# A change to a kernel

A Trainium2 kernel in raw Bass. Each change is traced through the code before it is run; then its result is given, and at the end why.

## The inputs

From the reference program:

~~~python
kernel_name = 'mk_gnn_ffn_d1_gnn_r8_0d09bc'
_drawn_inputs = setup_inputs
def setup_inputs(seed: int=0):
    np.random.seed(seed)
    _w = jnp.asarray
    def _rec_inputs():
        import jax
        import jax.numpy as jnp
        _gk = jax.random.key(seed)
        x = -0.000125 + 0.9999 * jax.random.normal(jax.random.fold_in(_gk, 1), (8192, 512), jnp.float32)
        src = jax.random.randint(jax.random.fold_in(_gk, 2), (131072,), 0, 8192, jnp.int32)
        dst = jax.random.randint(jax.random.fold_in(_gk, 3), (131072,), 0, 8192, jnp.int32)
        _o = jnp.argsort(dst, stable=True)
        src = src[_o]
        dst = dst[_o]
        edge_weight = jax.random.uniform(jax.random.fold_in(_gk, 12), (131072,), jnp.float32, 0.0, 0.999998)
        return (x, src, dst, edge_weight)
    x, src, dst, edge_weight = _rec_inputs()
    def _L0_gnn_setup():
        import jax, jax.numpy as jnp
        import numpy as np
        N_NODES = 8192
        N_EDGES = 65536
        FEAT_DIM = 512
        EMBED_DIM = 512
        key = jax.random.key(seed)
        k1, k2, k3, k4, k5 = jax.random.split(key, 5)
        x = jax.random.normal(k1, (N_NODES, FEAT_DIM), dtype=jnp.float32)
        limit = float(np.sqrt(6.0 / (EMBED_DIM + FEAT_DIM)))
        weight = jax.random.uniform(k2, (EMBED_DIM, FEAT_DIM), dtype=jnp.float32, minval=-limit, maxval=limit)
        row = jax.random.randint(k3, (N_EDGES,), 0, N_NODES, dtype=jnp.int64)
        col = jax.random.randint(k4, (N_EDGES,), 0, N_NODES, dtype=jnp.int64)
        vals = jax.random.uniform(k5, (N_EDGES,), dtype=jnp.float32)
        return {'x': x, 'weight': weight, 'row': row, 'col': col, 'vals': vals}
    _L0_gnn_all = _L0_gnn_setup()
    _L0_gnn_in = {k: v for k, v in _L0_gnn_all.items() if k in ('weight',)}
    del _L0_gnn_all
    def _L0_ffn_setup():
        import jax, jax.numpy as jnp
        import numpy as np
        MARK_AX = 0
        OP_MUL = 1
        OPCODE_BASE = 2
        ALU_LO, ALU_HI = (64, 80)
        AX_CARRY_LO, AX_CARRY_HI = (96, 112)
        OUTPUT_LO, OUTPUT_HI = (128, 144)
        NIB_A, NIB_B, RESULT, OP_START = (0, 1, 2, 3)
        GE_DIM = 160
        N_POS = 8
        N_LAYERS = 7
        OPCODE = 27
        def _decode_nibble(x16):
            return jnp.argmax(x16 > 0.5, axis=-1).astype(x16.dtype)
        key = jax.random.key(seed)
        k1, k2, k3 = jax.random.split(key, 3)
        x_bd = jax.random.uniform(k1, (4, 1024, 512), dtype=jnp.float32)
        W = jax.random.normal(k2, (N_LAYERS, GE_DIM, GE_DIM), dtype=jnp.float32) * 0.05
        b = jax.random.normal(k3, (N_LAYERS, GE_DIM), dtype=jnp.float32) * 0.01
        return {'x_bd': x_bd, 'W': W, 'b': b}
    _L0_ffn_all = _L0_ffn_setup()
    _L0_ffn_in = {k: v for k, v in _L0_ffn_all.items() if k in ('W', 'b')}
    del _L0_ffn_all
    return {'x': x, 'src': src, 'dst': dst, 'edge_weight': edge_weight, 'L0_gnn_weight': _L0_gnn_in['weight'], 'L0_ffn_W': _L0_ffn_in['W'], 'L0_ffn_b': _L0_ffn_in['b']}
def setup_inputs(seed=0):
    import zlib
    import numpy as np
    out = dict(_drawn_inputs(seed))
    spreads = {}
    factors = {}
    for name, (base, spread) in spreads.items():
        noise = np.random.default_rng([zlib.crc32(name.encode()), seed]).standard_normal(out[name].shape)
        drawn = base * np.exp(spread * noise) if base else spread * noise
        out[name] = jnp.asarray(drawn.astype(out[name].dtype))
    for name, factor in factors.items():
        out[name] = (out[name] * factor).astype(out[name].dtype)
    return out
~~~

## The kernel

This version passes the check below. Parts that the changes do not touch are left out, as marked.

~~~python
from contextlib import ExitStack
from itertools import chain, islice
import concourse.bass as bass
from concourse import mybir
F32 = mybir.dt.float32
I32 = mybir.dt.int32
I16 = mybir.dt.int16
BF16 = mybir.dt.bfloat16
ALU = mybir.AluOpType
ACT = mybir.ActivationFunctionType
AX_X = mybir.AxisListType.X
def gnn_ffn(nc, x, src, dst, edge_weight, gnn_w, ffn_w, ffn_b, x_blocks, out):
    P = 128
    N, D = x.shape
    E = src.shape[0]
    T = N // P
    KD = D // P
    PARTS = 4
    NC = E // (P * PARTS)
    NS = NC + T - 1
    NSP = NC + T
    AHEAD = 8
    MORE = 2 * AHEAD
    CH = PARTS * NC
# ... lines 25 to 31 stand in the diff
    XS = 8
    FILLED = 44
    SR = 8
    AGG = 4
    TURN_SLOTS = 6
    FFN_AT = STAGED_PARTS * NC + 64
    LOADS = 16
    FIRST_LOADS = 4
    LT = T // LOADS
    LAST_STEPS = 40
    L, G = ffn_w.shape[0], ffn_w.shape[1]
    GH = G // 2
# ... lines 44 to 46 left out
    QT = T // QUARTERS
    GS = 216
    PASSES = -(-QT * P // GS)
# ... lines 50 to 56 stand in the diff
    IN_A, IN_B, IN_OP, RESULT = 0, 1, 3 + 27, 2
    NIB0, OUT0 = 64, 128
# ... lines 59 to 61 left out
    def sort_slots():
        yield "pack", 0, 0
        for k in range(1, QB + 1):
            if k > 7:
                yield "turn", k, 0
# ... lines 67 to 73 stand in the diff
            if 7 < k < QB:
                yield "turn", k, 1
                for _ in range(TURN_SLOTS):
                    yield "rest", k, 1
# ... lines 78 to 83 left out
        for what in ("maxima", "counts", "rows"):
            yield what + " summed", 0, 0
            for _ in range(TURN_SLOTS):
                yield "rest", 0, 0
            yield what, 0, 0
    TURNS = 2 * (QB - 7) - 1
    SORT_SLOTS = list(sort_slots())
# ... lines 91 to 120 stand in the diff
    LAST = (PARTS - 1) * NS
    TURN_LAYER = [LAST + 20 + 20 * l for l in range(L - 2)]
    READ_LAYER = [at + 10 for at in TURN_LAYER]
    PREPARE = [LAST + NC + (h + 1) * QT for h in range(QUARTERS - 1)]
    RANK = [PREPARE[0] + 12, PREPARE[1] + 14]
    PLACE = [at + 14 for at in RANK]
    FIRST_HOTS = PLACE[0] + 1
# ... lines 128 to 135 stand in the diff
            return {"keys": 1.0, "weights": 0.9, "turned": 0.9, "flip": 0.4, "rest": 0.5}.get(what, 0.7)
        found = [0] * (PARTS * NS)
        for part in range(1, PARTS):
            shares = [share(what) for g, (what, _, _) in left if g == part]
            first, end = max(0, (part - 1) * NS - LAST_STEPS), part * NS - LAST_STEPS
            room, at = (end - first) / sum(shares), 0.0
# ... lines 142 to 146 left out
    with ctx:
        def sb(name, shape, dt=F32):
            return ctx.enter_context(nc.sbuf_tensor(name, shape, dt))
        def sem(name):
            return ctx.enter_context(nc.semaphore(name))
        h_dram = nc.dram_tensor("h_rows", [N, D], F32, kind="Internal").ap()
        EARLY = 2 * LH * 2 * GP + 4 * GP + 4 * 2 * GS
        AT_S = RING * D
        AT_EARLY = AT_S + SR * P
        AT_IOTA = AT_EARLY + EARLY
# ... lines 157 to 159 left out
        REGION = AT_TAB + NSP + NC + T
        rows = sb("rows", [P, T * D + REGION])
        x1 = rows[:, 0:T * D].rearrange("p (t f) -> p t f", f=D)
        region = rows[:, T * D:T * D + REGION]
        summed_dram = nc.dram_tensor("summed_rows", [(T - KEPT) * P, D], F32, kind="Internal").ap()
        def carver(start, end):
            at = [start]
            def carve(n, dt=F32):
                at[0] += n
                assert at[0] <= end, (at[0], end)
# ... lines 170 to 181 stand in the diff
        wide_ring = rows[:, KEPT * D:T * D + AT_S].rearrange("p (s f) -> p s f", s=WIDE)
        ring = region[:, 0:AT_S].rearrange("p (s f) -> p s f", s=RING)
        def ring_of(g):
            return (wide_ring, WIDE) if g < STAGED_PARTS else (ring, RING)
        spread = region[:, AT_S:AT_EARLY].rearrange("p (s n) -> p s n", s=SR)
        carve = carver(AT_EARLY, AT_IOTA)
# ... lines 188 to 199 left out
        carve = carver(AT_DATA, AT_SORT)
        parts = [(carve(NC, I32), carve(NC), carve(NC)) for _ in range(PARTS)]
        dst_i, src_f, weight = ([part[i] for part in parts] for i in range(3))
        carve = carver(AT_SORT, AT_TAB)
        keys = [carve(NC), carve(NC)]
# ... lines 205 to 209 left out
        carve = carver(AT_TAB, REGION)
# ... lines 211 to 213 left out
        carve = carver(0, AT_EARLY)
# ... lines 215 to 222 left out
        carve = carver(AT_SORT, AT_TAB)
# ... lines 224 to 226 left out
        carve = carver(AT_DATA, AT_DATA + 3 * (PARTS - 1) * NC)
# ... lines 228 to 248 left out
        ident = sb("ident", [P, P])
        before = sb("before", [P, P])
        ones = sb("ones", [P, P])
        part_i = sb("part_i", [P, 1], I32)
# ... lines 253 to 263 stand in the diff
        eps = sb("eps", [P, 1])
        x_sum = sb("x_sum", [P, T])
        x_sq = sb("x_sq", [P, T])
        x_neg = sb("x_neg", [P, T])
# ... lines 268 to 272 left out
        bias = sb("bias", [GP, 2, L - 1])
        fw_out = sb("fw_out", [GP, 2])
        b_out = sb("b_out", [1, 1])
        psum = ctx.enter_context(nc.psum_tensor("psum", [P, 8 * D], F32))
# ... lines 277 to 283 stand in the diff
            return bank(5 + 2 * (h % 2))[0:PIECES, 0:GS]
        spread_bank, out_bank = bank(6)[:, 0:GS], bank(4)[0:1, 0:2 * GS]
        def turned_layer(l):
            return bank(5 + l % 2)[0:GH, 0:2 * G]
        turned_keys = bank(KEY_BANK)[:, 0:NC]
        turned_weights = bank(WEIGHT_BANK)[:, 0:NC]
        counted = bank(WEIGHT_BANK)[:, NC:NC + T + 1]
        s_w = sem("w_loaded")
        s_edge = [[sem(f"{what}_loaded{g}") for what in ("src", "dst", "weight")] for g in range(PARTS)]
        s_x = [sem(f"x_loaded{i}") for i in range(LOADS)]
        s_const = sem("constants")
        s_v = sem("vector_steps")
# ... lines 296 to 303 stand in the diff
        s_tab = sem("parts_tabled")
        s_sum, s_wmean, s_wc = sem("row_sums"), sem("w_means"), sem("w_centred")
        s_wtr, s_wev = sem("w_transposed"), sem("w_evacuated")
        s_mean = sem("x_means_known")
# ... lines 308 to 314 stand in the diff
        s_free = sem("slots_free")
        s_fill = sem("late_rows_filled")
# ... lines 317 to 352 left out
        block = ctx.enter_context(nc.Block())
# ... lines 354 to 358 left out
        def ranges(g, i):
            first, last = max(0, i - NC + 1), min(T - 1, i)
            return ({"min_val": g * T + 1 + first, "max_val": g * T + 1 + last},
                    {"min_val": g * NC + 1 + i - last, "max_val": g * NC + 1 + i - first})
        def not_below_zero(eng, loaded, wanted):
            for of, to in zip(loaded, wanted):
                eng.reg_alu(to, of, 0, ALU.max)
# ... lines 366 to 382 stand in the diff
        def _(sp):
            def load_edges(g):
                for to, given, done_by in zip((src_f[g].bitcast(I32), dst_i[g], weight[g]), (src, dst, edge_weight), s_edge[g]):
                    sp.dma_start(to, given.rearrange("(g p t) -> g p t", g=PARTS, p=P)[g]).then_inc(done_by, 16)
# ... lines 387 to 390 left out
            def load_pair(b):
                if b >= XS // 2:
                    sp.wait_ge(s_mm, 2 * b - XS + 2)
                elif 2 * b >= XS - KD:
                    sp.wait_ge(s_wtr, KD)
# ... lines 396 to 406 left out
            to_fill = iter(range(FILLED, T, 2))
            more_x, more_edges = iter(range(FIRST_LOADS, LOADS)), iter(range(1, PARTS))
            for n in range(T):
                if n >= FILLED:
                    sp.wait_ge(s_fill, 16 * ((n - FILLED) // 2 + 1))
                sp.wait_ge(s_hev, n + 1)
                sp.dma_start(h_dram[n * P:(n + 1) * P, :], h_out[:, n % 4, :]).then_inc(s_hst[n % 4], 16)
                if n % 2:
                    if n // 2 + XS // 2 < T // 2:
                        load_pair(n // 2 + XS // 2)
                    late = next(to_fill, None) if n >= 2 * (LOADS - FIRST_LOADS) else None
                    if late is not None:
                        sp.dma_start(h_dram[late * P:(late + 2) * P, :], x[late * P:(late + 2) * P, :]).then_inc(s_fill, 16)
                    continue
                i = next(more_x, None)
                if i is not None:
                    load_x(i)
                    continue
                g = next(more_edges, None)
                if g is not None:
                    load_edges(g)
            def load_ffn():
                sp.wait_ge(s_fz, 3)
                for k in range(OUTS):
                    sp.wait_ge(s_summed[k], 16 * len(range(k, STAGED_PARTS * (T - KEPT), OUTS)))
# ... lines 432 to 459 left out
            late = OUT0 + 32
            def store_hots(h):
                for k, (first, n) in enumerate(HOT_TILES):
                    if first // QT == h:
                        sp.wait_ge(s_hot, k + 1)
                        sp.dma_start(out_v[:, first:first + n, OUT0:late], x1[:, first:first + n, OUT0:late]).then_inc(s_out, 16)
            for h in range(QUARTERS):
                t = slice(h * QT, (h + 1) * QT)
                sp.wait_ge(s_y, (h + 1) * QT)
                sp.dma_start(out_v[:, t, late:D], x1[:, t, late:D]).then_inc(s_out, 16)
# ... lines 470 to 476 left out
            with sp.If_ne(go, 0):
                sp.wait_ge(r_added, 1)
                for h in range(QUARTERS):
                    t = slice(h * QT, (h + 1) * QT)
                    sp.dma_start(out_v[:, t, OUT0:late], x1[:, t, OUT0:late]).then_inc(r_out, 16)
# ... lines 482 to 484 left out
        def _(pool):
            pool.iota(iota_p[:, :], [[1, P]], base=0, channel_multiplier=0,
                      allow_small_or_imprecise_dtypes=True).then_inc(s_const, 1)
            pool.iota(part_i[:, :], [[0, 1]], base=0, channel_multiplier=1).then_inc(s_const, 1)
# ... lines 489 to 492 left out
            pool.affine_select(out=ident[:, :], in_=ones[:, :], compare_op=ALU.is_equal, fill=0.0, base=0,
                               pattern=[[1, P]], channel_multiplier=-1).then_inc(s_const, 1)
            pool.affine_select(out=before[:, :], in_=ones[:, :], compare_op=ALU.is_gt, fill=0.0, base=0,
# ... lines 496 to 501 stand in the diff
            def slot_free(c):
                g, i = divmod(c, NC)
                if held[0] != c // MORE:
                    pool.wait_ge(s_tab, g + 1)
                    pool.reg_load(ends, chunk_end[row_of(g), i // MORE * MORE:(i // MORE + 1) * MORE])
                    held[0] = c // MORE
                not_below_zero(pool, ends[i % MORE:i % MORE + 1], [ended])
                pool.wait_ge(s_done, ended)
# ... lines 510 to 516 stand in the diff
                    pool.sem_inc(s_near, 1)
            for c in range(CH):
                g, i = divmod(c, NC)
                into, n_slots = ring_of(g)
                at = WIDE - n_slots + (c + 1) % n_slots
                if at in holds:
                    slot_free(holds[at])
                holds[at] = c
                if c >= RING:
                    pool.wait_ge(s_gat[c % RING], 16 * (c // RING))
                if i == 0:
                    pool.wait_ge(s_index, g + 1)
# ... lines 529 to 535 stand in the diff
                        pool.wait_ge(s_hst[u], 16 * (T // 4))
                pool.indirect_dma_start(
# ... lines 538 to 540 left out
            for h in range(QUARTERS):
                pool.wait_ge(s_mark, h + 1)
                for n in range(h * QT, (h + 1) * QT):
                    pool.tensor_scalar(x1[:, n, :], x1[:, n, :], gain[:, n:n + 1], shift[:, n:n + 1],
                                       ALU.mult, ALU.add).then_inc(s_y, 1)
        @block.scalar
        def _(act):
# ... lines 548 to 558 left out
            act.activation(w_sum[:, KD:2 * KD], w_sum[:, 0:KD], ACT.Copy, scale=-1.0 / D).then_inc(s_wmean, 1)
# ... lines 560 to 563 left out
            def x_sums(n):
                act.wait_ge(s_x[n // LT], 16)
# ... lines 566 to 573 left out
            def x_deviations(b):
                act.wait_ge(s_sum, sums[0])
                act.activation(x_sd[:, b * LT:(b + 1) * LT], x_sq[:, b * LT:(b + 1) * LT], ACT.Sqrt, bias=eps[:, 0:1],
                               scale=1.0 / D).then_inc(s_sd, 1)
            def w_out(k):
                act.wait_ge(s_wtr, k + 1)
                act.activation(wT[:, k, :], bank(k), ACT.Copy).then_inc(s_wev, 1)
            def h_rows_out(n):
                act.wait_ge(s_mm, n + 1)
                if n % LT == 0:
                    act.wait_ge(s_rstd, n // LT + 1)
# ... lines 585 to 603 stand in the diff
                        x_sums(n)
                        yield
# ... lines 606 to 617 left out
            for k in range(KD):
                w_out(k)
# ... lines 620 to 626 stand in the diff
                g, n = divmod(u, T)
                return g * OUTSIDE + n - KEPT if n >= KEPT else None
# ... lines 629 to 638 left out
            def seed(u):
# ... lines 640 to 646 left out
                act.activation(bank((u + 1) % AGG), given, ACT.Copy).then_inc(s_seed, 1)
# ... lines 648 to 652 left out
            def add_up(u, n):
                act.wait_ge(s_done, ended[0])
                k = outside(u)
                if k is not None and u // T < STAGED_PARTS:
                    if k >= OUTS:
                        act.wait_ge(s_summed[k % OUTS], 16 * (k // OUTS))
                    act.activation(summed_out[:, k % OUTS, :], bank((u + 1) % AGG), ACT.Copy).then_inc(s_agg, 1)
                else:
                    act.activation(x1[:, n, :], bank((u + 1) % AGG), ACT.Copy).then_inc(s_agg, 1)
# ... lines 662 to 668 left out
            def read_pack(h):
                act.wait_ge(s_pk, h + 1)
                act.activation(packed[:, h % 2, :], pack_bank(h), ACT.Copy).then_inc(s_pke, 1)
# ... lines 672 to 724 left out
            with act.If_ne(go, 0):
                for h in range(QUARTERS):
                    with act.Fori(1, PASSES) as m:
                        act.reg_load(go, active[0:1, h, bass.ds(m, 1)])
                        with act.If_ne(go, 0):
                            act.reg_add(passes, passes, 1)
                            act.wait_ge(r_pk, passes)
                            act.activation(packed[:, 0, :], pack_bank(0), ACT.Copy).then_inc(r_pke, 1)
# ... lines 733 to 739 left out
        def _(dve):
            steps = [0]
            def step(ins):
                steps[0] += 1
                ins.then_inc(s_v, 1)
                dve.wait_ge(s_v, steps[0])
            step(dve.memset(eps[:, :], EPS))
            dve.wait_ge(s_const, 2)
            dve.tensor_copy(part_f[:, :], part_i[:, :])
# ... lines 749 to 754 stand in the diff
                keys_now, weights_now = keys[0], weights[0]
                def both(a, j):
                    return a.rearrange("p (b s d) -> p b s d", s=2, d=1 << (j if j < 7 else j - 7))
                def pairs(a, j):
                    return both(a, j)[:, :, 0, :], both(a, j)[:, :, 1, :]
                def single(a, j):
                    return a.rearrange("p (b d) -> p b d", d=1 << (j if j < 7 else j - 7))
                for what, k, j in SORT_SLOTS:
                    if what == "pack":
                        dve.wait_ge(s_edge[g][0], 16)
                        dve.tensor_scalar(keys[1].bitcast(I32), src_f[g].bitcast(I32), KEY, 0x3C000000,
                                          ALU.logical_shift_left, ALU.bitwise_or).then_inc(s_sort[g], 1)
                        dve.wait_ge(s_edge[g][1], 16)
                        dve.wait_ge(s_sort[g], 1)
                        dve.tensor_tensor(keys[0].bitcast(I32), keys[1].bitcast(I32), dst_i[g], ALU.bitwise_or
                                          ).then_inc(s_sort[g], 1)
# ... lines 771 to 779 stand in the diff
                        if k == 1:
                            v = a.rearrange("p (b q) -> p b q", q=4)[:, :, 2:4]
                            dve.tensor_scalar(v, v, -1.0, None, ALU.mult).then_inc(s_sort[g], 1)
                        elif k < 7:
                            u = 1 << (k - 1)
                            v = a.rearrange("p (b q) -> p b q", q=4 * u)[:, :, u:3 * u]
                            dve.tensor_scalar(v, v, -1.0, None, ALU.mult).then_inc(s_sort[g], 1)
                        elif k == 7:
                            v = a.rearrange("p (b s q) -> p b s q", s=2, q=64)
# ... lines 789 to 798 stand in the diff
                        low, high = pairs(keys_now, j)
# ... lines 800 to 810 stand in the diff
                        dve.tensor_tensor(to_low, low, high, ALU.min).then_inc(s_sort[g], 1)
                        done += 3
# ... lines 813 to 818 stand in the diff
                                            both(weights_now, j)[:, :, ::-1, :]).then_inc(s_sort[g], 1)
                        done += 2
                        now = 1 - now
                        half = 1 - half
# ... lines 823 to 844 stand in the diff
                                          ).then_inc(s_index, 1)
                    elif what == "source":
                        src_i = keys[1 - now].bitcast(I32)
                        step(dve.tensor_scalar(src_i, keys[now].bitcast(I32), KEY, N - 1,
# ... lines 849 to 871 left out
                    elif what == "rows":
# ... lines 873 to 876 left out
                        dve.scalar_tensor_tensor(chunk_end[r, :], turned_weights[r, :], float(g * NS + 1),
                                                 iota_n[r, 0:NC], ALU.add, ALU.add).then_inc(s_tab, 1)
# ... lines 879 to 882 left out
            def invert(b):
                dve.wait_ge(s_sd, b + 1)
                dve.reciprocal(x_rstd[:, b * LT:(b + 1) * LT], x_sd[:, b * LT:(b + 1) * LT]).then_inc(s_rstd, 1)
# ... lines 886 to 919 left out
            def done(ins):
# ... lines 921 to 977 left out
            def slot_hots(h):
                for i in range(QT):
                    last = hot_of_tile(h, i, slot_hot(h))
# ... lines 981 to 1028 left out
            def pick(first, n, unread):
                for i in range(n):
                    last = dve.scalar_tensor_tensor(unread[:, i, :], iota_n[:, 1:GS + 1], slot_of[:, first + i:first + i + 1],
# ... lines 1032 to 1049 left out
            def add_hots(h):
                buffer, packs = ((1, 2), (0, 3), (0, 3), (1, 4))[h]
# ... lines 1052 to 1086 left out
            with dve.If_ne(go, 0):
                dve.wait_ge(s_out, 16 * (2 * QUARTERS + len(HOT_TILES)))
                for h in range(QUARTERS):
                    t = slice(h * QT, (h + 1) * QT)
                    with dve.Fori(1, PASSES) as m:
                        dve.reg_load(go, active[0:1, h, bass.ds(m, 1)])
                        with dve.If_ne(go, 0):
                            dve.reg_add(passes, passes, 1)
                            again(dve.tensor_scalar(slot_of[:, t], slot_of[:, t], -float(GS), None, ALU.add))
                            for i in range(QT):
                                last = hot_of_tile(h, i, two_hots[:, 0])
                            last.then_inc(r_hotf, 1)
# ... lines 1099 to 1108 left out
        def _(pe):
            pe.wait_ge(s_const, 5)
            def turn_w():
                pe.wait_ge(s_wc, KD)
                for k in range(KD):
                    for j in range(KD):
                        last = pe.transpose(bank(k)[:, j * P:(j + 1) * P], w_load[:, j, k * P:(k + 1) * P], ident[:, :])
                    last.then_inc(s_wtr, 1)
            def multiply(n):
                pe.wait_ge(s_xt[n // 2 % (XS // 2)], 16 * (n // XS + 1))
                if n < 4:
                    pe.wait_ge(s_wev, KD)
                else:
# ... lines 1122 to 1139 stand in the diff
                last.then_inc(s_turn_w[g], 1)
            def turn_maxima(g):
                steps, buffer = progress(TURNS)
                pe.wait_ge(s_sort[g], steps)
                for b in range(NC // P):
                    last = pe.transpose(bank(KEY_BANK)[:, b * P:(b + 1) * P], keys[buffer][:, b * P:(b + 1) * P], ident[:, :])
                last.then_inc(s_stair[g], 1)
            def sum_counts(g):
                pe.wait_ge(s_fin[g], 2)
                blocks = NC // P
# ... lines 1150 to 1152 left out
                for b in range(blocks):
                    last = pe.matmul(counted[0:T, T:T + 1], below[:, b * T:(b + 1) * T], ones[:, 0:1],
                                     start=(b == 0), stop=(b == blocks - 1))
                last.then_inc(s_stair[g], 1)
            def sum_rows(g):
                buffer = progress(TURNS)[1]
# ... lines 1159 to 1163 left out
            turned = [0] * PARTS
            def of_sort(g, what):
# ... lines 1166 to 1174 stand in the diff
                    sum_counts(g)
                elif what == "rows summed":
                    sum_rows(g)
# ... lines 1178 to 1186 stand in the diff
                    pe.wait_ge(s_fwe, l - 1)
                for d in range(2):
                    for e in range(2):
                        o = d * G + e * GH
                        last = pe.transpose(turned_layer(l)[:, o:o + GH], fw_load[:, e, l, d * GH:(d + 1) * GH],
                                            ident[0:GH, 0:GH])
                last.then_inc(s_fwt, 1)
# ... lines 1194 to 1202 left out
            def sum_pack(h, hots, into):
                for i in range(QT):
                    last = pe.matmul(into, f_in[:, h * QT + i, 0:PIECES], hots[:, i, :], start=(i == 0), stop=(i == QT - 1))
# ... lines 1206 to 1255 left out
            def first_layer(e, of_pass):
                for s in range(2):
                    last = pe.matmul(halves(0)[e][:, s * GS:(s + 1) * GS], fw_in[0:PIECES, s, half_rows[e]], packed[:, of_pass, :],
# ... lines 1259 to 1263 left out
            def last_layer():
                for d in range(2):
                    last = pe.matmul(out_bank, fw_out[:, d:d + 1], act_f[:, (L - 2) % 2, d, :],
# ... lines 1267 to 1286 left out
            for h in range(QUARTERS):
                for l in range(L - 1):
                    if l:
                        for d in range(2):
                            pe.wait_ge(s_fa[d], h * (L - 1) + l)
                            for e in range(2):
                                last = layer(l, d, e)
# ... lines 1294 to 1316 left out
            with pe.If_ne(go, 0):
                for h in range(QUARTERS):
                    with pe.Fori(1, PASSES) as m:
                        pe.reg_load(go, active[0:1, h, bass.ds(m, 1)])
                        with pe.If_ne(go, 0):
# ... lines 1322 to 1327 left out
                            for l in range(1, L - 1):
                                pe.reg_add(layers, layers, 1)
                                for d in range(2):
                                    pe.wait_ge(r_fa[d], layers)
                                    for e in range(2):
                                        last = layer(l, d, e)
# ... lines 1334 to 1342 left out
def kernel(**inputs):
# ... lines 1344 to 1354 left out
    blocks = _np.ascontiguousarray(_np.asarray(inputs["x"]).reshape(nodes // 128, 128, width // 128, 128).transpose(0, 3, 2, 1)
# ... lines 1356 to 1362 left out
~~~

## The check

Each version is built for the chip and then run in the instruction-level simulator with its race detector on. The run must end, and the outputs must be finite and agree with the reference within bounds. A version can fail by a data race, a semaphore race, a deadlock, NaN or inf, wrong values, a read of memory that it has not written, or a refusal by the build. The simulator fills memory that was never written with NaN and refuses most reads of bytes that still belong to an earlier tile. The race detector takes semaphore waits and drains, with what follows from them, as order. Queue order serves between TensorE's matmuls and transposes, except in the row-tile case below; on another engine it does not order a compute instruction's write after an earlier compute instruction's read, whatever the distance. It also counts as data races, when nothing orders them, two engines on one PSUM bank and 32-partition quadrant, reads included; two matmuls from different row tiles of one tiling mode into one bank and quadrant; and two Pool instructions in which different Q7 cores both read or both write the same 16 partitions, the cores being counted from each operand's start partition. A wait on an engine's compute instruction covers its earlier compute instructions. Most reads of SBUF or PSUM bytes last written under another tensor's name are refused, padding included.

## Change 1, to the kernel above

~~~diff
--- before.py
+++ after.py
@@ -25,7 +25,7 @@
     KEY = 13
     QB = (NC * P).bit_length() - 1
     RING = 10
-    KEPT = 32
+    KEPT = 4
     STAGED_PARTS = 2
     WIDE = T - KEPT + RING
     SEEDS, OUTS = 3, 3
@@ -50,7 +50,6 @@
     HOT_TILES = [(h * QT, QT) for h in range(QUARTERS - 1)] + [(T - QT, QT // 2), (T - QT // 2, QT // 2)]
     PIECES = 7
     RANK_BEHIND = (1, 1)
-    FAR_BEHIND = 2
     SPREAD_BEHIND = 1
     PACK_BEHIND = 3
     MARK_AX, OP_MUL, OPVAL = 0, 1, 2 + 27
@@ -67,7 +66,8 @@
                 for _ in range(TURN_SLOTS):
                     yield "rest", k, 0
                 yield "turned", k, 0
-            yield "flip", k, 0
+            if k <= 7:
+                yield "flip", k, 0
             for j in reversed(range(min(k, 7) if k <= 7 else 7, k) if k > 7 else range(k)):
                 yield "keys", k, j
                 yield "weights", k, j
@@ -91,30 +91,35 @@
     ON_TENSOR = ("turn", "maxima summed", "counts summed", "rows summed")
     assert sum(what == "turn" for what, _, _ in SORT_SLOTS) == TURNS
     assert sum(what == "weights" for what, _, _ in SORT_SLOTS) % 2 == 1
+    def flips_behind(k, j):
+        return k >= 7 and k < QB and j == 0
     def plan():
-        vector_times = {"pack": 6.0, "flip": 0.3, "keys": 0.65, "weights": 0.65, "turned": 1.9, "maxima": 2.5,
+        vector_times = {"pack": 6.7, "flip": 0.38, "keys": 0.6, "weights": 0.556, "turned": 0.0, "maxima": 2.5,
                         "counts": 2.0, "rows": 2.0, "index": 0.4, "source": 0.8}
-        turn, tile, start = 0.9, 3.43, 15.5
+        turn, of_block, back, start = 0.75, 0.8575, 0.5, 15.5
+        tile = KD * of_block
         vector, tensor, n, behind, inverts, b = 3.0, start, 0, [], [], 0
         end = start + T * tile + turn * (TURNS + 3)
         head, is_open = 0, False
         for g in range(2):
-            for at, (what, _, _) in enumerate(SORT_SLOTS):
+            for at, (what, k, j) in enumerate(SORT_SLOTS):
                 if g and vector > end - 12.0 and not is_open:
                     head = at
                     break
                 if what in ON_TENSOR:
-                    while n < T - 1 and tensor + tile / 2 < vector:
-                        tensor, n = tensor + tile, n + 1
+                    while n < KD * T - 2 and tensor + of_block / 2 < vector:
+                        tensor, n = tensor + of_block, n + 1
                     behind.append((n, g, what))
-                    vector = tensor = max(vector, tensor)
-                    vector, tensor = vector + turn, tensor + turn
+                    vector = max(vector, tensor) + back
+                    tensor = max(vector - back, tensor) + turn
                     is_open = True
                 elif what != "rest":
                     is_open = False
                 vector += vector_times.get(what, 0.0)
+                if what == "weights" and flips_behind(k, j):
+                    vector += 0.25
                 inverts.append(0)
-                while b < LOADS and (vector > start + (b * LT + 1) * tile or what in ON_TENSOR and b <= n // LT):
+                while b < LOADS and (vector > start + (b * LT + 1.7) * tile or what in ON_TENSOR and b <= n // (KD * LT)):
                     inverts[-1], b = inverts[-1] + 1, b + 1
         inverts[-1] += LOADS - b
         return behind, inverts, head
@@ -128,8 +133,7 @@
     FIRST_PACK = PARTS * NS - 6
     assert READ_LAYER[-1] < PREPARE[0] and PLACE[0] < RANK[1] and PLACE[1] < PARTS * NS
     assert FIRST_HOTS + QT // 2 < FIRST_PACK
-    BEHIND_TILE, INVERTS, HEAD = plan()
-    HEAD_TURNS = sum(what == "turn" for what, _, _ in SORT_SLOTS[:HEAD])
+    BEHIND_BLOCK, INVERTS, HEAD = plan()
     def slots_with_steps():
         left = [(g, slot) for g in range(1, PARTS) for slot in SORT_SLOTS[HEAD if g == 1 else 0:]]
         def share(what):
@@ -170,12 +174,11 @@
                 v = region[:, at[0] - n:at[0]]
                 return v if dt == F32 else v.bitcast(dt)
             return carve
-        carve = carver(0, AT_EARLY)
-        wT = carve(KD * D).rearrange("p (k f) -> p k f", k=KD)
-        all_xT = carve(XS * D)
+        all_xT = region[:, AT_S - XS * D:AT_S]
         xT = all_xT.rearrange("p (s k n) -> p s k n", s=XS, k=KD)
         w_load = all_xT[:, (XS - KD) * D:XS * D].rearrange("p (k f) -> p k f", k=KD)
-        carve = carver(AT_EARLY, AT_IOTA)
+        carve = carver(AT_S, AT_IOTA)
+        wT = carve(KD * D).rearrange("p (k f) -> p k f", k=KD)
         h_out = carve(4 * D).rearrange("p (s f) -> p s f", s=4)
         junk = carve(D).bitcast(BF16).rearrange("p (s f) -> p s f", s=2)
         far_f = carve(NC)
@@ -253,11 +256,12 @@
         part_f = sb("part_f", [P, 1])
         odd_i = sb("odd_i", [P, 1], I32)
         odd_sign = sb("odd_sign", [P, 2])
+        bits_i = sb("bits_i", [P, 8], I32)
+        signs = sb("signs", [P, 8])
         top_f = sb("top_f", [P, NC // P])
         top_i = sb("top_i", [P, NC // P], I32)
-        far_col = sb("far_col", [P, 1])
-        far_one = sb("far_one", [1, 2])
-        far_i = sb("far_i", [1, 2], I32)
+        far_one = sb("far_one", [1, 1])
+        far_i = sb("far_i", [1, 1], I32)
         m_col = sb("m_col", [T, 1])
         last_col = sb("last_col", [T, 1])
         w_sum = sb("w_sum", [P, 2 * KD])
@@ -277,7 +281,7 @@
         banks = psum[:, 0:AGG * D].rearrange("p (t f) -> p t f", t=AGG)
         def bank(i, n=1):
             return psum[:, i * D:(i + n) * D]
-        FAR_BANK, LOW_BANK, KEY_BANK, WEIGHT_BANK = 4, 4, 6, 7
+        LOW_BANK, KEY_BANK, WEIGHT_BANK = 4, 6, 7
         def ranks(h):
             return bank((7, 7, 6, 4)[h])[:, 0:QT + 1]
         def pack_bank(h):
@@ -296,8 +300,6 @@
         s_sort = [sem(f"sort_steps{g}") for g in range(PARTS)]
         s_turn_k = [sem(f"keys_turned_psum{g}") for g in range(PARTS)]
         s_turn_w = [sem(f"weights_turned_psum{g}") for g in range(PARTS)]
-        s_key_in = [sem(f"keys_turned{g}") for g in range(PARTS)]
-        s_wgt_in = [sem(f"weights_turned{g}") for g in range(PARTS)]
         s_index = sem("parts_indexed")
         s_fin = [sem(f"staircase_steps{g}") for g in range(PARTS)]
         s_stair = [sem(f"staircase_sums{g}") for g in range(PARTS)]
@@ -308,7 +310,8 @@
         s_sd, s_rstd = sem("x_deviations"), sem("x_deviations_inverted")
         s_xt = [sem(f"xT_loaded{j}") for j in range(XS // 2)]
         s_mm, s_hev = sem("multiplied"), sem("h_evacuated")
-        s_far, s_far_turned, s_far_known = sem("far_column"), sem("far_turned"), sem("far_known")
+        s_far_f = sem("far_rows_float")
+        s_far, s_far_known = sem("farthest_row_float"), sem("farthest_row_known")
         s_hst = [sem(f"h_stored{u}") for u in range(4)]
         s_gat = [sem(f"rows_gathered{k}") for k in range(RING)]
         s_landed = sem("chunks_landed")
@@ -366,17 +369,18 @@
         def row_of(g):
             return slice(32 * g, 32 * g + 1)
         SORT_STEPS = {"pack": 3, "flip": 1, "keys": 3, "weights": 2}
-        BY_SCALAR = (TURNS, HEAD_TURNS) + (0,) * (PARTS - 2)
+        def steps_of(what, k, j):
+            return SORT_STEPS.get(what, 0) + (what == "weights" and flips_behind(k, j))
         def weights_of(g):
             return other_weights, weight[g]
         def progress(turn):
             steps = turns = buffer = 0
-            for what, _, _ in SORT_SLOTS:
+            for what, k, j in SORT_SLOTS:
                 if what == "turn":
                     if turns == turn:
                         break
                     turns += 1
-                steps += SORT_STEPS.get(what, 0)
+                steps += steps_of(what, k, j)
                 buffer ^= what == "weights"
             return steps, buffer
         @block.sync
@@ -496,6 +500,12 @@
                                pattern=[[1, P]], channel_multiplier=-1).then_inc(s_const, 1)
             pool.iota(rev[:, :], [[0, 4], [-1, 16]], base=16, channel_multiplier=0,
                       allow_small_or_imprecise_dtypes=True).then_inc(s_const, 1)
+            pool.wait_ge(s_edge[0][1], 16)
+            pool.tensor_copy(far_f, dst_i[0]).then_inc(s_far_f, 1)
+            pool.wait_ge(s_far_f, 1)
+            pool.tensor_reduce(far_one[:, :], far_f, mybir.AxisListType.XYZWC, ALU.max).then_inc(s_far, 1)
+            pool.wait_ge(s_far, 1)
+            pool.tensor_copy(far_i[:, :], far_one[:, :]).then_inc(s_far_known, 1)
             ends = counters(pool, *[f"chunk_end{k}" for k in range(MORE)])
             ended, far_read, far = counters(pool, "chunk_ended", "rows_read", "rows_wanted")
             held, holds = [None], {}
@@ -510,7 +520,10 @@
                 pool.sem_inc(s_free, 1)
             def near_rows_stored():
                 pool.wait_ge(s_far_known, 1)
-                pool.reg_load(far_read, far_i[0:1, 1:2])
+                pool.reg_load(far_read, far_i[0:1, 0:1])
+                pool.reg_alu(far_read, far_read, 9, ALU.logical_shift_right)
+                pool.reg_alu(far_read, far_read, 16, ALU.mult)
+                pool.reg_alu(far_read, far_read, 16, ALU.add)
                 pool.reg_alu(far, far_read, 0, ALU.max)
                 for u in range(4):
                     pool.wait_ge(s_hst[u], far)
@@ -529,7 +542,7 @@
                 if c == 0:
                     pool.wait_ge(s_sd, LOADS)
                     near_rows_stored()
-                if c + 1 == T - KEPT:
+                if c + 1 == WIDE - XS:
                     pool.wait_ge(s_mm, T)
                 if c == NC:
                     for u in range(4):
@@ -585,19 +598,6 @@
                 if n >= 4:
                     act.wait_ge(s_hst[n % 4], 16 * (n // 4))
                 act.activation(h_out[:, n % 4, :], bank(n % 4), ACT.Copy, scale=x_rstd[:, n:n + 1]).then_inc(s_hev, 1)
-            turned_out = [0, 0]
-            def turn_out(g):
-                turn = turned_out[g]
-                turned_out[g] += 1
-                buffer = progress(turn)[1]
-                act.wait_ge(s_turn_k[g], turn + 1)
-                act.activation(keys[buffer], turned_keys, ACT.Copy).then_inc(s_key_in[g], 1)
-                act.wait_ge(s_turn_w[g], turn + 1)
-                act.activation(weights_of(g)[buffer], turned_weights, ACT.Copy).then_inc(s_wgt_in[g], 1)
-            def turns_out(n):
-                for tile, g, what in BEHIND_TILE:
-                    if tile == n and what == "turn":
-                        turn_out(g)
             def statistics():
                 for b in range(LOADS):
                     for n in range(b * LT, (b + 1) * LT):
@@ -620,7 +620,6 @@
             some_statistics(2 * LT + 2)
             for n in range(T):
                 h_rows_out(n)
-                turns_out(n)
                 some_statistics(4)
             OUTSIDE = T - KEPT
             def outside(u):
@@ -749,6 +748,20 @@
             step(dve.tensor_scalar(odd_i[:, :], part_i[:, :], 1, None, ALU.bitwise_and))
             step(dve.tensor_scalar(odd_sign[:, 1:2], odd_i[:, :], 2.0, -1.0, ALU.mult, ALU.add))
             step(dve.tensor_scalar(odd_sign[:, 0:1], odd_sign[:, 1:2], -1.0, None, ALU.mult))
+            for i in range(7):
+                last = dve.tensor_scalar(bits_i[:, i:i + 1], part_i[:, :], i, 1, ALU.logical_shift_right, ALU.bitwise_and)
+            step(last)
+            step(dve.tensor_scalar(signs[:, 0:7], bits_i[:, 0:7], -2.0, 1.0, ALU.mult, ALU.add))
+            dve.tensor_tensor(signs[:, 0:6], signs[:, 0:6], signs[:, 1:7], ALU.mult)
+            step(dve.tensor_scalar(signs[:, 7:8], signs[:, 6:7], -1.0, None, ALU.mult))
+            def flip_rows(k, a):
+                if k < 14:
+                    return dve.tensor_scalar(a, a, signs[:, k - 8:k - 7], None, ALU.mult)
+                blocks = a.rearrange("p (b n) -> p b n", n=P)
+                if k == 14:
+                    dve.tensor_scalar(blocks[:, 0::2, :], blocks[:, 0::2, :], signs[:, 6:7], None, ALU.mult)
+                    return dve.tensor_scalar(blocks[:, 1::2, :], blocks[:, 1::2, :], signs[:, 7:8], None, ALU.mult)
+                return dve.tensor_scalar(blocks[:, 1::2, :], blocks[:, 1::2, :], -1.0, None, ALU.mult)
             def sort_edges(g):
                 done = turns = now = half = 0
                 weights = weights_of(g)
@@ -771,9 +784,6 @@
                         dve.wait_ge(s_edge[g][2], 16)
                         dve.tensor_copy(weights_now, weight[g]).then_inc(s_sort[g], 1)
                         done += 3
-                        if g == 0:
-                            step(dve.tensor_copy(far_f, dst_i[g]))
-                            dve.tensor_reduce(far_col[:, :], far_f, AX_X, ALU.max).then_inc(s_far, 1)
                     elif what == "flip":
                         a = keys[now]
                         dve.wait_ge(s_sort[g], done)
@@ -789,10 +799,6 @@
                             dve.tensor_scalar(v[:, :, 0, :], v[:, :, 0, :], odd_sign[:, 0:1], None, ALU.mult)
                             dve.tensor_scalar(v[:, :, 1, :], v[:, :, 1, :], odd_sign[:, 1:2], None, ALU.mult
                                               ).then_inc(s_sort[g], 1)
-                        else:
-                            u = 1 << (k - 8)
-                            v = a.rearrange("p (b q) -> p b q", q=min(4 * u, NC))[:, :, u:min(3 * u, NC)]
-                            dve.tensor_scalar(v, v, -1.0, None, ALU.mult).then_inc(s_sort[g], 1)
                         done += 1
                         dve.wait_ge(s_sort[g], done)
                     elif what == "keys":
@@ -800,11 +806,11 @@
                         to_low, to_high = pairs(keys[1 - now], j)
                         swap = single(swaps[half], j)
                         dve.wait_ge(s_sort[g], done - 1)
+                        if turns:
+                            dve.wait_ge(s_turn_k[g], turns)
                         dve.tensor_tensor(swap, low, high, ALU.is_gt).then_inc(s_sort[g], 1)
-                        if turns > BY_SCALAR[g]:
+                        if turns:
                             dve.wait_ge(s_turn_w[g], turns)
-                        elif turns:
-                            dve.wait_ge(s_wgt_in[g], turns)
                         dve.wait_ge(s_sort[g], done)
                         dve.tensor_copy(weights[1 - now], weights_now).then_inc(s_sort[g], 1)
                         dve.wait_ge(s_sort[g], done + 1)
@@ -813,6 +819,10 @@
                     elif what == "weights":
                         dve.wait_ge(s_sort[g], done - 1)
                         dve.tensor_tensor(to_high, low, high, ALU.max).then_inc(s_sort[g], 1)
+                        if flips_behind(k, j):
+                            dve.wait_ge(s_sort[g], done + 1)
+                            flip_rows(k + 1, keys[1 - now]).then_inc(s_sort[g], 1)
+                            done += 1
                         dve.wait_ge(s_sort[g], done)
                         dve.copy_predicated(both(weights[1 - now], j),
                                             swap.unsqueeze(2).to_broadcast(both(weights_now, j).shape),
@@ -823,22 +833,7 @@
                         keys_now, weights_now = keys[now], weights[now]
                     elif what == "turned":
                         turns += 1
-                        if g == 0 and turns == FAR_BEHIND:
-                            dve.wait_ge(s_far_turned, 1)
-                            step(dve.tensor_reduce(far_one[:, 0:1], bank(FAR_BANK)[0:1, 0:P], AX_X, ALU.max))
-                            step(dve.tensor_copy(far_i[:, 0:1], far_one[:, 0:1]))
-                            step(dve.tensor_scalar(far_i[:, 1:2], far_i[:, 0:1], 9, T // 4 - 1,
-                                                   ALU.logical_shift_right, ALU.bitwise_and))
-                            step(dve.tensor_copy(far_one[:, 1:2], far_i[:, 1:2]))
-                            dve.tensor_scalar(far_i[:, 1:2], far_one[:, 1:2], 16.0, 16.0, ALU.mult, ALU.add
-                                              ).then_inc(s_far_known, 1)
-                        if turns <= BY_SCALAR[g]:
-                            dve.wait_ge(s_key_in[g], turns)
-                        else:
-                            weights_now = turned_weights
-                            dve.wait_ge(s_turn_k[g], turns)
-                            dve.tensor_copy(keys_now, turned_keys).then_inc(s_key_in[g], 1)
-                            dve.wait_ge(s_key_in[g], turns)
+                        keys_now, weights_now = turned_keys, turned_weights
                     elif what == "index":
                         dve.wait_ge(s_sort[g], done)
                         dve.tensor_scalar(dst_i[g], keys[now].bitcast(I32), N - 1, None, ALU.bitwise_and
@@ -1122,18 +1117,18 @@
                     pe.wait_ge(s_hev, n - 3)
                 for k in range(KD):
                     last = pe.matmul(bank(n % 4), xT[:, n % XS, k, :], wT[:, k, :], start=(k == 0), stop=(k == KD - 1))
-                last.then_inc(s_mm, 1)
+                    if k == KD - 1:
+                        last.then_inc(s_mm, 1)
+                    for block, g, what in BEHIND_BLOCK:
+                        if block == KD * n + k:
+                            of_sort(g, what)
             def turn_edges(g, turn):
                 steps, buffer = progress(turn)
                 pe.wait_ge(s_sort[g], steps - 1)
-                if 0 < turn <= BY_SCALAR[g]:
-                    pe.wait_ge(s_key_in[g], turn)
                 for b in range(NC // P):
                     last = pe.transpose(bank(KEY_BANK)[:, b * P:(b + 1) * P], keys[buffer][:, b * P:(b + 1) * P], ident[:, :])
                 last.then_inc(s_turn_k[g], 1)
                 pe.wait_ge(s_sort[g], steps)
-                if 0 < turn <= BY_SCALAR[g]:
-                    pe.wait_ge(s_wgt_in[g], turn)
                 for b in range(NC // P):
                     last = pe.transpose(bank(WEIGHT_BANK)[:, b * P:(b + 1) * P],
                                         weights_of(g)[buffer][:, b * P:(b + 1) * P], ident[:, :])
@@ -1166,9 +1161,6 @@
                 if what == "turn":
                     turn_edges(g, turned[g])
                     turned[g] += 1
-                    if g == 0 and turned[g] == FAR_BEHIND - 1:
-                        pe.wait_ge(s_far, 1)
-                        pe.transpose(bank(FAR_BANK)[0:1, 0:P], far_col[:, :], ident[:, :]).then_inc(s_far_turned, 1)
                 elif what == "maxima summed":
                     turn_maxima(g)
                 elif what == "counts summed":
@@ -1178,9 +1170,6 @@
             turn_w()
             for n in range(T):
                 multiply(n)
-                for tile, g, what in BEHIND_TILE:
-                    if tile == n:
-                        of_sort(g, what)
             def turn_layer(l):
                 pe.wait_ge(s_fw, 32)
                 if l >= 2:
~~~

### Trace

1. Hunks in order.
- `KEPT` 32→4: `WIDE` 42→70, `OUTSIDE` 32→60.
- `FAR_BEHIND` removed. The `flip` slot exists only for k<=7, and `flips_behind` is added.
- `plan` counts PE blocks (KD per tile), and `BEHIND_TILE` becomes `BEHIND_BLOCK`.
- `all_xT` moves to region[1024:5120], and `wT` moves to region[5120:7168] ahead of `h_out`, `junk`, `far_f`.
- New `bits_i`, `signs`; `far_one` and `far_i` become [1,1]; `far_col` and `FAR_BANK` go.
- `s_key_in`, `s_wgt_in`, `s_far_turned` go; `s_far_f` arrives.
- `steps_of` feeds `progress`.
- Pool computes the farthest row from `dst_i[0]`; its registers do the shift and scaling.
- The gather wait moves to `c + 1 == WIDE - XS`.
- ACT loses `turn_out`. DVE builds `signs` and `flip_rows`, and reads turned keys straight from PSUM bank 6.
- PE sort work sits between matmul blocks.

2. Sizes. N=8192, D=512, T=64, KD=4, NC=256, QB=15. The wide ring covers `rows[:, 4*512 : 64*512+5120]` = 60*512+5120 = 35840 = 70*512, so the view divides. Slots 60..69 are region[0:5120]. `all_xT` begins at region 1024, which is slot 62. Chunk c=61 goes to slot (61+1)%70=62, and there c+1=62=WIDE-XS triggers `pool.wait_ge(s_mm, T)`. Slots 60 and 61 hold none of the moved early buffers. The first x1 slot is guarded at c=0 by `pool.wait_ge(s_sd, LOADS)`, since ACT's statistics precede its Sqrt. The ring move closes for those buffers.

3. Ring change at g=2. c=512 gives 60+513%10=63, last held by c=482 (483%70=63). c=519 gives slot 60, held by 479. The dictionary `holds` names each, and `slot_free` reloads `ends` when `c // MORE` changes (30, then 29). s_gat[c%10] is waited to 16*(c//10). This closes.

4. Early space. wT 2048 + h_out 2048 + junk 512 + far_f 256 = 4864 words, against 1024+EARLY. EARLY contains `LH` and `GP`, whose lines are left out, so the total cannot be formed. `wT` now overlaps `spread` at region[5120:6144]. Before, those bytes were xT slots 6 and 7, read by tiles 62 and 63, so the first spread write already had to follow the last multiplications. That wait is on a line left out.

5. New signs. For k=8..13 the removed flip negated the columns where turned bits k-8 and k-7 differ. `signs[:, k-8]` is the product of ±1 for partition bits k-8 and k-7, the same elements in the unturned layout. k=14 uses bit 6 and the block bit: `signs[:,6]` and its negative in column 7. k=15 negates block 1, as the old u=128 slice did. `step(last)` covers the seven `bits_i` columns. The in-place product reads column i+1 before column i+1 is written in stream order. The values are right.

6. Counts with the extra step. Let done=d after `keys`. `max` brings s_sort to d+1, `flip_rows` waits for d+1 and brings d+2, and `copy_predicated` brings d+3. `done` becomes d+1, then +2 = d+3. `progress` adds 3 for that slot through `steps_of`. PE waits `steps - 1` = d+2 before reading keys, which is the flip, and `steps` for weights. This closes.

7. Turn buffers. PE reads `keys[now]` while DVE waits on `s_turn_k[g]` before the compare. `to_low` writes `keys[1-now]`. The copy into `weights[1-now]` comes after `s_turn_w[g]`. The next write of bank 6 waits on s_sort steps that follow every DVE read of that bank. There is no bank conflict.

8. Operands. `keys_now = turned_keys` makes `dve.tensor_tensor(swap, low, high, ALU.is_gt)`, and the min and max after it, take both tensor inputs from PSUM. The Trainium skill's page on PSUM allows a VectorE instruction one such input and says that a second reads as zeros with no error reported. On the chip this spoils the sort. Whether the builder refuses it or the simulator models it is not shown. This remains a real fault with an uncertain symptom.

9. PE placement. n is capped at KD*T-2=254, tile 63 block 2. Sort work inside an accumulation group writes banks 6 and 7, while the group is in bank n%4=3. For a turn at tile m, the plan issues inverses for b<=m//4, whose statistics ACT reaches before tile m. No cycle appears in the printed waits.

10. The far row on Pool. New lines: `pool.wait_ge(s_edge[0][1], 16)`, then `pool.tensor_copy(far_f, dst_i[0]).then_inc(s_far_f, 1)`, then a reduce, then a copy to `far_i`. Each is chained by a wait. The max is at most 8191, and 8191>>9=15, so 15*16+16=256=16*(T//4). The value is sound. Who writes `dst_i[0]` afterwards?

11. DVE does, in slot `index` with g=0: `dve.wait_ge(s_sort[g], done)`, then `dve.tensor_scalar(dst_i[g], keys[now].bitcast(I32), N - 1, ...)` with `.then_inc(s_index, 1)`. That overwrites all 256 columns Pool reads. Before the change the far-row copy was on DVE under `step(...)`, whose wait ordered it. Is there now an edge from the Pool read to this write?

12. s_sort[0] is raised only by DVE. DVE also waits on s_turn_k, s_turn_w and s_stair, raised by PE, and on s_sd, raised by ACT. An indirect path would need a Pool increment issued after the copy. After it Pool raises s_far_f, s_far and s_far_known, and all three are waited on by Pool alone. All `s_const` increments come before the copy, so waits on them do not cover it. Next, `counters` and definitions follow, and at c=0 `holds` is empty, c<RING, and Pool blocks at `pool.wait_ge(s_index, g + 1)`. s_near, s_free and s_gat come only after that, and so after the DVE write itself has raised s_index. No other engine can therefore learn that the copy ended before `index` runs. Pool's s_index wait orders the write before later Pool work, not the earlier read before the write.

13. Could elapsed time close it? The sort is long and the copy short, but the checker takes only waits and drains as order. Pool read and DVE write of `dst_i[0]` stay unordered on every schedule.

14. Ranking. The unordered `dst_i[0]` pair is certain from the printed lines. The two-PSUM operand might be refused at build, or give wrong values if modelled, and stands second. The forecast is a data race report between Pool's `tensor_copy(far_f, dst_i[0])` and DVE's `index` write.

Verdict before the run: it fails with a data race (chance of passing: 12 in 100).

### Result

The version was refused by the build.

~~~text
AssertionError: tensor_tensor: in0 and in1 cannot both be in PSUM; an instruction reads at most one non-scalar input from PSUM (copy one to SBUF first)
  line 1349, in kernel: gnn_ffn(nc, *args)
  line 738, in gnn_ffn: @block.vector
  line 883, in _: for what, ready in zip(chain(sort_edges(0), islice(second, HEAD)), INVERTS):
  line 811, in sort_edges: dve.tensor_tensor(swap, low, high, ALU.is_gt).then_inc(s_sort[g], 1)
~~~

## Trying a fix

Step 8 found this: line 811's `is_gt` takes `low` and `high` from `turned_keys`, so the assertion refuses in0 and in1. The keys must return to SBUF; one copy also serves min and max. The `dst_i[0]` race of steps 10 to 13 needs its wait.

~~~diff
--- before.py
+++ after.py
@@ -834,6 +834,10 @@
                     elif what == "turned":
                         turns += 1
-                        keys_now, weights_now = turned_keys, turned_weights
+                        dve.wait_ge(s_turn_k[g], turns)
+                        step(dve.tensor_copy(keys_now, turned_keys))
+                        weights_now = turned_weights
                     elif what == "index":
+                        if g == 0:
+                            dve.wait_ge(s_far_known, 1)
                         dve.wait_ge(s_sort[g], done)
                         dve.tensor_scalar(dst_i[g], keys[now].bitcast(I32), N - 1, None, ALU.bitwise_and
~~~

All three comparisons now read SBUF, while weights stay one PSUM input. The copy follows `s_turn_k`, hence the transposes' reads of `keys[now]`, and `step` orders later reads without changing `s_sort` counts. `s_far_known` puts Pool's read of `dst_i[0]` before the `index` write, and Pool needs nothing from DVE to raise it. Left-out waits over the moved `wT`, `h_out` and `far_f`, and the unbuilt PE block, remain the main risk. Chance of passing: 66 in 100.

The patched version passed the check.

The run confirms that the refusal is gone; the patched version was not run on a chip. The patch cures the fault, but gives up the direct read of the turned keys from PSUM; ACT's `turn_out` stays removed. "The keys must return to SBUF" is too strong: the message asks for only one of the two inputs in SBUF, so copying all the keys was one choice among others. The wait on `s_far_known` was not tested alone, and it also covers the reduce and the conversion, where `s_far_f` would cover the read of `dst_i[0]`. "Pool needs nothing from DVE" rests partly on left-out lines 489 to 492.

## Why change 1 failed

A VectorE instruction may take at most one tensor input from PSUM: the assertion says so, and the Trainium skill's PSUM page states the same limit. Before the change, ACT's `turn_out`, or DVE's `dve.tensor_copy(keys_now, turned_keys)`, brought the keys to SBUF before any compare. The weights could stay in PSUM, because `dve.tensor_copy(weights[1 - now], weights_now)` has that one tensor input; `copy_predicated` reads them too, beside the mask `swap`, whose allocation stands on a left-out line.

On a chip. The build refuses this version, so no program exists and nothing reaches a chip.

The trace in hindsight. Step 8 found the real cause and quoted the instruction, but left its symptom open: "Whether the builder refuses it or the simulator models it is not shown." Step 14 then ranked it below the race, so its forecast and the verdict of a data race were wrong: the result is a refusal by the build. Both operands are visibly in PSUM when the program is built, which is before any race can be looked for. A breach of an operand rule, certain from the printed code, should have gone first; the page alone did not promise a builder check, yet the check's list names a refusal by the build.

Steps 10 to 13 name a second fault: Pool's `pool.tensor_copy(far_f, dst_i[0])` against DVE's write of `dst_i[0]` in `index`. The printed waits support it, and the patched version adds `dve.wait_ge(s_far_known, 1)` before that write. Since the build stopped first and both edits went in together, no run shows whether the detector would have reported it.

To carry over. When a change lets VectorE read from PSUM what it read from SBUF before, list the memory of both tensor inputs of each instruction that reads them. Two in PSUM break an operand rule, and where the build checks the rule, as here, the breach is reported ahead of any race, because the build comes before the run.
